# A change to a kernel

A Trainium2 kernel in raw Bass. Each change is traced through the code before it is run; then its result is given, and at the end why.

## The reference

~~~python
import numpy as np
import jax
import jax.numpy as jnp
def _softmax(x, axis=-1):
    return jax.nn.softmax(x, axis=axis)
def _gelu(x):
    return jax.nn.gelu(x, approximate=True)
def _silu(x):
    return jax.nn.silu(x)
def _sigmoid(x):
    return jax.nn.sigmoid(x)
def _layernorm(x, axis=-1, eps=1e-05):
    m = jnp.mean(x, axis=axis, keepdims=True)
    v = jnp.var(x, axis=axis, keepdims=True)
    return (x - m) / jnp.sqrt(v + eps)
def _scatter_add(tgt, idx, src, axis=0):
    return tgt.at[idx].add(src)
def _segment_sum(src, seg, n):
    return jax.ops.segment_sum(src, seg, n)
kernel_name = 'mk_xattn_ffn_d1_seqx_r8_773ff0'
def setup_inputs(seed: int=0):
    np.random.seed(seed)
    _w = jnp.asarray
    def _rec_inputs():
        import jax
        import jax.numpy as jnp
        _rk = jax.random.key(seed)
        x = -0.0002928 + 1 * jax.random.normal(jax.random.fold_in(_rk, 1), (8, 128, 128), jnp.float32)
        _lenS = 128 - jax.random.randint(jax.random.fold_in(_rk, 7), (8,), 0, max(1, 128 // 4) + 1, jnp.int32)
        _lenS2 = 128 - jax.random.randint(jax.random.fold_in(_rk, 8), (8,), 0, max(1, 128 // 4) + 1, jnp.int32)
        _ctx_1024P = jax.random.normal(jax.random.fold_in(_rk, 11), (8, 16, 128), jnp.float32)
        _ctx_1024c = jax.random.dirichlet(jax.random.fold_in(_rk, 511), 0.3 * jnp.ones((16,), jnp.float32), (8, 128))
        _ctx_1024t = jnp.einsum('bsk,bkd->bsd', _ctx_1024c, _ctx_1024P)
        _ctx_1024t = _ctx_1024t * jax.lax.rsqrt(jnp.mean(jnp.square(_ctx_1024t)) + 1e-12) * 0.953939
        ctx_1024 = -1.39393e-06 + 0.999914 * (_ctx_1024t + 0.3 * jax.random.normal(jax.random.fold_in(_rk, 611), (8, 128, 128), jnp.float32))
        return (x, ctx_1024)
    x, ctx_1024 = _rec_inputs()
    def _L0_xattn_setup():
        import jax, jax.numpy as jnp
        import numpy as np
        D_MODEL = 128
        NUM_HEADS = 16
        D_K = D_MODEL // NUM_HEADS
        key = jax.random.key(seed)
        ks = jax.random.split(key, 11)
        B, S, D = (2, 256, D_MODEL)
        s = 1.0 / np.sqrt(D)
        return {'query': jax.random.normal(ks[0], (B, S, D), jnp.float32), 'key': jax.random.normal(ks[1], (B, S, D), jnp.float32), 'value': jax.random.normal(ks[2], (B, S, D), jnp.float32), 'Wq': jax.random.normal(ks[3], (D, D), jnp.float32) * s, 'bq': jnp.zeros((D,), jnp.float32), 'Wk': jax.random.normal(ks[4], (D, D), jnp.float32) * s, 'bk': jnp.zeros((D,), jnp.float32), 'Wv': jax.random.normal(ks[5], (D, D), jnp.float32) * s, 'bv': jnp.zeros((D,), jnp.float32), 'Wo': jax.random.normal(ks[6], (D, D), jnp.float32) * s, 'bo': jnp.zeros((D,), jnp.float32)}
    _L0_xattn_all = _L0_xattn_setup()
    _L0_xattn_in = {k: v for k, v in _L0_xattn_all.items() if k in ('Wq', 'bq', 'Wk', 'bk', 'Wv', 'bv', 'Wo', 'bo')}
    del _L0_xattn_all
    def _L0_ffn_setup():
        import jax, jax.numpy as jnp
        import numpy as np
        E = 8
        K = 2
        C = 128
        F = 256
        EPS = 1e-05
        key = jax.random.key(seed)
        ks = jax.random.split(key, 6)
        x = jax.random.normal(ks[0], (2, 128, C), dtype=jnp.float32)
        ln_gamma = 1.0 + 0.02 * jax.random.normal(ks[1], (C,), dtype=jnp.float32)
        ln_beta = 0.02 * jax.random.normal(ks[2], (C,), dtype=jnp.float32)
        gate_w = jax.random.normal(ks[3], (E, C), dtype=jnp.float32) / np.sqrt(C)
        w1 = jax.random.normal(ks[4], (E, F, C), dtype=jnp.float32) / np.sqrt(C)
        w2 = jax.random.normal(ks[5], (E, C, F), dtype=jnp.float32) / np.sqrt(F)
        return {'x': x, 'ln_gamma': ln_gamma, 'ln_beta': ln_beta, 'gate_w': gate_w, 'w1': w1, 'w2': w2}
    _L0_ffn_all = _L0_ffn_setup()
    _L0_ffn_in = {k: v for k, v in _L0_ffn_all.items() if k in ('ln_gamma', 'ln_beta', 'gate_w', 'w1', 'w2')}
    del _L0_ffn_all
    return {'x': x, 'ctx_1024': ctx_1024, 'L0_xattn_Wq': _L0_xattn_in['Wq'], 'L0_xattn_bq': _L0_xattn_in['bq'], 'L0_xattn_Wk': _L0_xattn_in['Wk'], 'L0_xattn_bk': _L0_xattn_in['bk'], 'L0_xattn_Wv': _L0_xattn_in['Wv'], 'L0_xattn_bv': _L0_xattn_in['bv'], 'L0_xattn_Wo': _L0_xattn_in['Wo'], 'L0_xattn_bo': _L0_xattn_in['bo'], 'L0_ffn_ln_gamma': _L0_ffn_in['ln_gamma'], 'L0_ffn_ln_beta': _L0_ffn_in['ln_beta'], 'L0_ffn_gate_w': _L0_ffn_in['gate_w'], 'L0_ffn_w1': _L0_ffn_in['w1'], 'L0_ffn_w2': _L0_ffn_in['w2']}
def reference(x, ctx_1024, L0_xattn_Wq, L0_xattn_bq, L0_xattn_Wk, L0_xattn_bk, L0_xattn_Wv, L0_xattn_bv, L0_xattn_Wo, L0_xattn_bo, L0_ffn_ln_gamma, L0_ffn_ln_beta, L0_ffn_gate_w, L0_ffn_w1, L0_ffn_w2):
    import jax
    import jax.numpy as jnp
    def _L0_xattn_ref(query, key, value, Wq, bq, Wk, bk, Wv, bv, Wo, bo):
        import jax, jax.numpy as jnp
        import numpy as np
        D_MODEL = 128
        NUM_HEADS = 16
        D_K = D_MODEL // NUM_HEADS
        B, S, D = query.shape
        H, Dk = (NUM_HEADS, D_K)
        q = (query @ Wq + bq).reshape(B, S, H, Dk).transpose(0, 2, 1, 3)
        k = (key @ Wk + bk).reshape(B, S, H, Dk).transpose(0, 2, 1, 3)
        v = (value @ Wv + bv).reshape(B, S, H, Dk).transpose(0, 2, 1, 3)
        scores = jnp.einsum('bhqd,bhkd->bhqk', q, k) / jnp.sqrt(jnp.float32(Dk))
        attn = jax.nn.softmax(scores, axis=-1)
        out = jnp.einsum('bhqk,bhkd->bhqd', attn, v)
        out = out.transpose(0, 2, 1, 3).reshape(B, S, D)
        return out @ Wo + bo
    def _L0_ffn_ref(x, ln_gamma, ln_beta, gate_w, w1, w2):
        import jax, jax.numpy as jnp
        import numpy as np
        E = 8
        K = 2
        C = 128
        F = 256
        EPS = 1e-05
        B, T, Cc = x.shape
        xf = x.reshape(-1, Cc)
        mu = jnp.mean(xf, axis=-1, keepdims=True)
        var = jnp.var(xf, axis=-1, keepdims=True)
        rn = (xf - mu) * jax.lax.rsqrt(var + EPS) * ln_gamma + ln_beta
        logits = rn @ gate_w.T
        probs = jax.nn.softmax(logits, axis=-1)
        rw, sel = jax.lax.top_k(probs, K)
        comb = jnp.sum(jax.nn.one_hot(sel, E, dtype=xf.dtype) * rw[..., None], axis=1)
        h = jax.nn.gelu(jnp.einsum('nc,efc->enf', xf, w1), approximate=False)
        y = jnp.einsum('enf,ecf->enc', h, w2)
        out = jnp.einsum('enc,ne->nc', y, comb)
        return out.reshape(B, T, Cc)
    x = x + _L0_xattn_ref(_layernorm(x, axis=-1), ctx_1024, ctx_1024, L0_xattn_Wq, L0_xattn_bq, L0_xattn_Wk, L0_xattn_bk, L0_xattn_Wv, L0_xattn_bv, L0_xattn_Wo, L0_xattn_bo)
    x = x + _L0_ffn_ref(_layernorm(x, axis=-1), L0_ffn_ln_gamma, L0_ffn_ln_beta, L0_ffn_gate_w, L0_ffn_w1, L0_ffn_w2)
    return x
_drawn_inputs = setup_inputs
def setup_inputs(seed=0):
    import zlib
    import numpy as np
    out = dict(_drawn_inputs(seed))
    spreads = {'L0_xattn_bq': (0.0, 0.1),
     'L0_xattn_bk': (0.0, 2.0),
     'L0_xattn_bv': (0.0, 0.1),
     'L0_xattn_bo': (0.0, 0.1)}
    factors = {'L0_ffn_ln_gamma': 25.774, 'L0_ffn_ln_beta': 17.638}
    for name, (base, spread) in spreads.items():
        noise = np.random.default_rng([zlib.crc32(name.encode()), seed]).standard_normal(out[name].shape)
        drawn = base * np.exp(spread * noise) if base else spread * noise
        out[name] = jnp.asarray(drawn.astype(out[name].dtype))
    for name, factor in factors.items():
        out[name] = (out[name] * factor).astype(out[name].dtype)
    return out
~~~

## The kernel

This version passes the check below. Parts that the changes do not touch are left out, as marked.

~~~python
from contextlib import ExitStack
import concourse.bass as bass
from concourse import mybir
F32 = mybir.dt.float32
F32R = mybir.dt.float32r
BF16 = mybir.dt.bfloat16
I32 = mybir.dt.int32
ALU = mybir.AluOpType
ACT = mybir.ActivationFunctionType
AX_X = mybir.AxisListType.X
P = 128
B, S, D = 8, 128, 128
H, DK = 16, 8
G = H // 2
E, F = 8, 256
FH = F // P
EPS = 1e-5
# ... lines 18 to 20 left out
VW = DK + 1
WIN = 128
VCOLS = H * VW + WIN - VW
# ... lines 24 to 30 stand in the diff
        def sem(name):
# ... lines 32 to 48 stand in the diff
        k_part = sb("k_part", [P, 3, B * S], BF16)
        q_part = sb("q_part", [P, 3, B * S], BF16)
        rest = sb("rest", [P, 4, HALF * S])
        k_res = sb("k_res", [P, G, B, S], BF16)
        q_res = sb("q_res", [P, G, B, S], BF16)
        v_res = sb("v_res", [P, B, VCOLS])
# ... lines 55 to 60 left out
        prob = [sb(f"prob{h}", [P, 2, G // 2, S]) for h in range(2)]
        rden = sb("rden", [P, 2, H // 2])
        o_n = [sb(f"o_n{u}", [P, D]) for u in range(2)]
# ... lines 64 to 79 stand in the diff
        rk = sb("rk", [P, 2, B, E, E])
        rank = sb("rank", [P, B, E])
        comb = sb("comb", [P, B, E])
# ... lines 83 to 88 left out
        ps = ctx.enter_context(nc.psum_tensor("ps", [P, 8, 512], F32))
        ps_s = ps[:, 0:2, :].rearrange("p j (g n) -> p j g n", n=S)
        ps_t = ps[:, 2:4, :].rearrange("p j (g n) -> p j g n", n=S)
        ps_o = [ps[:, 4 + h, :] for h in range(2)]
        ps_a, ps_b = ps[:, 6, :], ps[:, 7, :]
# ... lines 94 to 104 stand in the diff
        proj_done = [sem(f"proj{n}_done") for n in range(4)]
        hi_done = [sem(f"hi{n}_done") for n in range(4)]
        rest_done = [sem(f"rest{n}_done") for n in range(4)]
        mid_done = [sem(f"mid{n}_done") for n in range(4)]
        lo_done = [sem(f"lo{n}_done") for n in range(4)]
        stack_k = [sem(f"stack_k{h}") for h in range(2)]
        stack_q = [sem(f"stack_q{h}") for h in range(2)]
        vproj_done, v_done = sem("vproj_done"), sem("v_done")
        v_in = [sem(f"v_in{u}") for u in range(2)]
        kst_done, qst_done = sem("kst_done"), sem("qst_done")
        row_in = [sem(f"row_in{u}") for u in range(2)]
        s_done, max_done, nmh_done, nm_done, nmT_done, nmT_sb = (
            sem(n) for n in ("s_done", "max_done", "nmh_done", "nm_done", "nmT_done", "nmT_sb"))
        t_done, p_done, av_done, rden_done, on_done = (
            sem(n) for n in ("t_done", "p_done", "av_done", "rden_done", "on_done"))
# ... lines 120 to 128 stand in the diff
        w2_in = [sem(f"w2_in{u}") for u in range(2)]
        w1h_done, w1l_done = sem("w1h_done"), sem("w1l_done")
        f1_done, gelu_done, f2_done, cw_done, acc_done = (
            sem(n) for n in ("f1_done", "gelu_done", "f2_done", "cw_done", "acc_done"))
        out_done = sem("out_done")
        block = ctx.enter_context(nc.Block())
        def after(eng, s, n):
            if not isinstance(n, int) or n > 0:
                eng.wait_ge(s, n)
        def both(t, c):
            return 2 * t + c
# ... lines 140 to 147 left out
                    step(B // 2 - 1, c, B - 2 + c)
            return run
# ... lines 150 to 163 stand in the diff
                        if seg_part[s] == want:
                            sp.wait_ge(s_ready, 1)
                            sp.wait_ge(fill, 1 + h)
                            dst = res[s:P:DK, :, HALF * h:HALF * (h + 1), :].rearrange("p g b n -> p g (b n)")
                            src = part[:, want, HALF * S * h:HALF * S * (h + 1)]
# ... lines 169 to 211 left out
        def _(pool):
            steps = [0]
            def chained(ins, t=None):
# ... lines 215 to 264 stand in the diff
        @block.scalar
        def _(act):
# ... lines 267 to 273 stand in the diff
                                     ACT.Identity).then_inc(mid_done[n], 1)
            def xnT_copy(h):
# ... lines 276 to 299 stand in the diff
                after(act, row_in[c % 2], 32 * (t + c // 2))
                nc.scalar.activation(nm_T[c % 2][:, :], ps_nm, ACT.Identity).then_inc(nmT_sb, 1)
            def oT_copy(t, c):
# ... lines 303 to 312 stand in the diff
                if b == 0:
                    act.wait_ge(in_kones, 32)
                after(act, t_done, 2 * both(t, c) - 2)
                nc.scalar.activation(k_st[c % 2][:, :, :], k_res[:, :, both(t, c), :], ACT.Identity)\
                    .then_inc(kst_done, 1)
# ... lines 318 to 339 stand in the diff
                k = 4 * t + n
                act.wait_ge(f1_done, k + 1)
# ... lines 342 to 350 left out
        def _(dve):
# ... lines 352 to 359 left out
            def normal(h):
                dve.wait_ge(rstd1_done, h + 1)
                for b in range(HALF * h, HALF * (h + 1)):
                    nc.vector.tensor_scalar(xn[:, b, :], x_all[:, b, :], mv1[:, b, 0:1], rs1[:, 1, b:b + 1],
                                            ALU.subtract, ALU.mult).then_inc(xn_done, 1)
# ... lines 365 to 371 stand in the diff
                nc.vector.tensor_tensor(part[:, 2, a], rest[:, n, :], part[:, 1, a], ALU.subtract)\
# ... lines 373 to 384 stand in the diff
                nc.vector.tensor_copy(q_st[c % 2][:, :, :], q_res[:, :, both(t, c), :]).then_inc(qst_done, 1)
            stats(0)
            normal(0)
            parts(0, 0, bk_sb, k_part, 0)
            stats(1)
            parts(1, 2, bq_sb, q_part, 0)
# ... lines 391 to 418 stand in the diff
                after(dve, nm_done, b - 1)
                nc.vector.tensor_reduce(mx[c % 2][:, :, 4 * h:4 * h + 4], ps_s, AX_X, ALU.max)\
                    .then_inc(max_done, 1)
            def minus(t, c):
                b = both(t, c)
                u = c % 2
                dve.wait_ge(max_done, 2 * b + 2)
                after(dve, nmT_done, b - 1)
                nc.vector.tensor_scalar(nm[u][:, :, 0, :], mx[u][:, :, :], -1.0, None, ALU.mult).then_inc(nmh_done, 1)
                dve.wait_ge(nmh_done, b + 1)
# ... lines 429 to 444 stand in the diff
                u = c % 2
                dve.wait_ge(op_done, b + 1)
                if c < 2 and isinstance(t, int):
                    dve.wait_ge(xb_done, 1)
                nc.vector.tensor_tensor(x_all[:, b, :], ps_op, x_all[:, b, :], ALU.add).then_inc(x1_done, 1)
                dve.wait_ge(xb_done, 1)
                dve.wait_ge(x1_done, b + 1)
                nc.vector.bn_stats(stats2[u][:, :], x_all[:, b, :]).then_inc(st2_done, 1)
# ... lines 453 to 501 stand in the diff
                after(dve, f1_done, CH * (e - 1))
# ... lines 503 to 512 left out
            def chained(ins):
                steps[0] += 1
                ins.then_inc(gate_step, 1)
                dve.wait_ge(gate_step, steps[0])
            def over_e(a):
                return a.rearrange("p (b o) -> p b o", o=1).broadcast_to([P, B, E])
# ... lines 519 to 532 stand in the diff
            dve.wait_ge(lexp_done, 1)
            chained(nc.vector.tensor_reduce(lsum[:, :], pr[:, :, :], AX_X, ALU.add))
# ... lines 535 to 537 left out
            for b in range(B):
                mine = prob_e[:, b, :].rearrange("p (e o) -> p e o", o=1).broadcast_to([P, E, E])
                their = prob_e[:, b, :].rearrange("p (o e) -> p o e", o=1).broadcast_to([P, E, E])
                nc.vector.tensor_tensor(rk[:, 0, b, :, :], their, mine, ALU.is_gt).then_inc(gate_step, 1)
# ... lines 542 to 548 stand in the diff
            chained(nc.vector.tensor_tensor(gt, gt, eq, ALU.add))
            chained(nc.vector.tensor_reduce(rank[:, :, :], rk[:, 0, :, :, :], AX_X, ALU.add))
# ... lines 551 to 560 left out
            def accumulate(t, n):
# ... lines 562 to 565 left out
                for i in range(4):
                    tile = 4 * ch + i
                    last = nc.vector.scalar_tensor_tensor(
# ... lines 569 to 581 left out
            experts(E // 2 - 1, False)
# ... lines 583 to 622 stand in the diff
                b = both(t, c)
# ... lines 624 to 628 left out
                for i in range(4):
                    for j in range(2):
                        last = nc.tensor.matmul(ps_s[:, j, i, :], q_st[u][rows64(j), 4 * h + i, :],
                                                k_st[u][rows64(j), 4 * h + i, :], start=True, stop=True)
                last.then_inc(s_done, 1)
            def scores_T(t, c, h):
# ... lines 635 to 639 left out
                for i in range(4):
                    for j in range(2):
                        last = nc.tensor.matmul(ps_t[:, j, i, :], k_st[u][rows64(j), 4 * h + i, :],
                                                q_st[u][rows64(j), 4 * h + i, :], start=True, stop=True)
                last.then_inc(t_done, 1)
            def minus_T(t, c, b):
# ... lines 646 to 683 stand in the diff
                    scores(t, c + 1, 1)
# ... lines 685 to 687 left out
                if b + 1 < B:
# ... lines 689 to 697 stand in the diff
                    scores(t, c + 2, 0)
            attention_steps(step)(pe)
            products(B // 2 - 1, 1, 1)
# ... lines 701 to 714 stand in the diff
                e = 2 * t + n // 2
# ... lines 716 to 718 left out
                for fh in range(FH):
                    w = slice(P * fh, P * fh + P)
                    for i, (l, r) in enumerate(((w1_lo, xf_hi), (w1_hi, xf_lo), (w1_hi, xf_hi))):
                        last = nc.tensor.matmul(ps[:, 2 * (n % 2) + fh, :], l[u][:, w], r[:, a],
                                                start=(i == 0), stop=(i == 2))
                last.then_inc(f1_done, 1)
            def second(t, n):
# ... lines 726 to 731 left out
                for i in range(4):
                    for fh in range(FH):
                        last = nc.tensor.matmul(ps[:, 4 + n % 2, 128 * i:128 * i + 128],
# ... lines 735 to 749 left out
def kernel(**inputs):
    import ml_dtypes
    import numpy as np
    import concourse.bacc as bacc
# ... lines 754 to 778 stand in the diff
    nc = bacc.Bacc("TRN2", target_bir_lowering=False, num_devices=1)
    args = {k: nc.dram_tensor(f"in_{k}", v.shape, mybir.dt.from_np(v.dtype), kind="ExternalInput").ap()
            for k, v in arrays.items()}
    out = nc.dram_tensor("out", (B, S, D), F32, kind="ExternalOutput").ap()
    build(nc, out=out, **args)
    r = run(nc, [{f"in_{k}": v for k, v in arrays.items()}], core_ids=[0])
    return r.results[0]["out"]
~~~

## The check

Each version is built for the chip and then run in the instruction-level simulator with its race detector on. The run must end, and the outputs must be finite and agree with the reference within bounds. A version can fail by a data race, a semaphore race, a deadlock, NaN or inf, wrong values, a read of memory that it has not written, or a refusal by the build. The simulator fills memory that was never written with NaN and refuses most reads of bytes that still belong to an earlier tile.

## Change 1, to the kernel above

~~~diff
--- before.py
+++ after.py
@@ -24,7 +24,7 @@
 HALF = 4
 CH = 2
 UNITS = E * CH
-def build(nc, x, ctxT, Wq, Wk, Wv, Wo, bq, bk, bv, bo, gamma, beta, gateT, w1T, w2T, ident, low, ones, out):
+def build(nc, x, ctxT, pack_k, pack_v, row, w1T, w2T, ones, out):
     with ExitStack() as ctx:
         def sb(name, shape, dt=F32):
             return ctx.enter_context(nc.sbuf_tensor(name, shape, dt))
@@ -32,17 +32,21 @@
             return ctx.enter_context(nc.semaphore(name))
         x_all = sb("x_all", [P, B, D])
         ctx_T = sb("ctx_T", [P, B * S])
-        wq_sb, wk_sb, wv_sb, wo_sb = (sb(n, [P, D]) for n in ("wq_sb", "wk_sb", "wv_sb", "wo_sb"))
-        bq_sb, bk_sb, gam_sb, bet_sb = (sb(n, [P, 1]) for n in ("bq_sb", "bk_sb", "gam_sb", "bet_sb"))
-        bv_sb, bo_sb = sb("bv_sb", [P, D]), sb("bo_sb", [P, D])
-        gate_sb = sb("gate_sb", [P, E])
-        id_sb = sb("id_sb", [P, P])
+        pk = sb("pk", [P, 3 * D + 4 + E])
+        wk_sb, wq_sb, id_sb = (pk[:, D * i:D * i + D] for i in range(3))
+        bk_sb, bq_sb, gam_sb, bet_sb = (pk[:, 3 * D + i:3 * D + i + 1] for i in range(4))
+        gate_sb = pk[:, 3 * D + 4:3 * D + 4 + E]
+        pv = sb("pv", [P, 2 * D])
+        wv_sb, wo_sb = pv[:, 0:D], pv[:, D:2 * D]
+        rw = sb("rw", [P, 2 * D + E * E])
+        bv_sb, bo_sb = rw[:, 0:D], rw[:, D:2 * D]
+        low_sb = rw[:, 2 * D:2 * D + E * E]
         id_bf = sb("id_bf", [P, P], BF16)
-        low_sb = sb("low_sb", [P, E, E])
         ones_mat = sb("ones_mat", [P, P])
         stats1 = sb("stats1", [P, B, 6])
         mv1 = sb("mv1", [P, B, 2])
-        consts = sb("consts", [P, 2, B])
+        consts = sb("consts", [P, 3, B])
+        warm = sb("warm", [P, 1])
         rs1 = sb("rs1", [P, 2, B])
         xn = sb("xn", [P, B, D])
         xn_T = sb("xn_T", [P, B * S])
@@ -64,16 +68,15 @@
         o_T = [sb(f"o_T{u}", [P, S]) for u in range(2)]
         stats2 = [sb(f"stats2{u}", [P, 6]) for u in range(2)]
         mv2 = [sb(f"mv2{u}", [P, 2]) for u in range(2)]
-        rs2 = [sb(f"rs2{u}", [P, 2, 1]) for u in range(2)]
+        rs2 = [sb(f"rs2{u}", [P, 4, 1]) for u in range(2)]
         xf = [sb(f"xf{u}", [P, D]) for u in range(2)]
+        xf_T = sb("xf_T", [P, B * S])
         stats3 = sb("stats3", [P, B, 6])
         mv3 = sb("mv3", [P, B, 2])
         rs3 = sb("rs3", [P, 2, B])
         xf_hi = sb("xf_hi", [P, B * S], F32R)
         xf_lo = sb("xf_lo", [P, B * S], F32R)
         gb = sb("gb", [P, 2, E])
-        g_hi, g_lo = sb("g_hi", [P, E], F32R), sb("g_lo", [P, E], F32R)
-        gsum = sb("gsum", [P, 2, E])
         lg = sb("lg", [P, 4, B, E])
         lmax, lsum, lrec = sb("lmax", [P, B]), sb("lsum", [P, B]), sb("lrec", [P, B])
         pr = sb("pr", [P, B, E])
@@ -94,11 +97,14 @@
         ps_nm = ps_a[0:4 * G, 0:S // 2].bitcast(BF16)
         ps_xT = ps_a[:, 128:256]
         ps_oT, ps_op = ps_b[:, 0:128], ps_b[:, 128:256]
+        ps_lg = ps_b[:, 256:256 + B * E]
+        ps_gs = ps_b[:, 384:384 + 2 * E]
         in_x = [sem(f"in_x{h}") for h in range(2)]
-        in_ctx, in_wk, in_wq, in_wv, in_wo = (sem(n) for n in ("in_ctx", "in_wk", "in_wq", "in_wv", "in_wo"))
-        in_misc, in_id, in_kones = sem("in_misc"), sem("in_id"), sem("in_kones")
+        in_ctx = [sem(f"in_ctx{h}") for h in range(2)]
+        in_pk, in_pv, in_rw = sem("in_pk"), sem("in_pv"), sem("in_rw")
+        in_kones = sem("in_kones")
         filled_c, filled_k, filled_q, filled_v, filled_1 = sem("filled_c"), sem("filled_k"), sem("filled_q"), sem("filled_v"), sem("filled_1")
-        id_ready = sem("id_ready")
+        id_ready, warm_done = sem("id_ready"), sem("warm_done")
         st1_done, mv1_done, rstd1_done, xn_done = sem("st1_done"), sem("mv1_done"), sem("rstd1_done"), sem("xn_done")
         pool_step = sem("pool_step")
         xnT_done, xnT_sb = sem("xnT_done"), sem("xnT_sb")
@@ -120,9 +126,8 @@
         oT_done, oT_sb, op_done, x1_done, st2_done, mv2_done, rstd2_done, xf_done, st3_done = (
             sem(n) for n in ("oT_done", "oT_sb", "op_done", "x1_done", "st2_done", "mv2_done", "rstd2_done",
                              "xf_done", "st3_done"))
-        xT_done, xhi_done, xlo_done, xb_done = sem("xT_done"), sem("xhi_done"), sem("xlo_done"), sem("xb_done")
-        gb_done, ghi_done, glo_done, gsum_mm, gsum_done = (
-            sem(n) for n in ("gb_done", "ghi_done", "glo_done", "gsum_mm", "gsum_done"))
+        xT_done, xT_sb, xhi_done, xlo_done, xb_done = sem("xT_done"), sem("xT_sb"), sem("xhi_done"), sem("xlo_done"), sem("xb_done")
+        gb_done = sem("gb_done")
         mv3_done, rstd3_done, lg_mm, gate_step, lexp_done, comb_done = (
             sem(n) for n in ("mv3_done", "rstd3_done", "lg_mm", "gate_step", "lexp_done", "comb_done"))
         w1_in = [sem(f"w1_in{u}") for u in range(2)]
@@ -150,14 +155,16 @@
         @block.sync
         def _(sp):
             x_v = x.rearrange("b s d -> s b d")
-            sp.dma_start(x_all[:, 0:HALF, :], x_v[:, 0:HALF, :]).then_inc(in_x[0], 16)
-            sp.dma_start(wk_sb[:, :], Wk).then_inc(in_wk, 16)
-            sp.dma_start(ctx_T[:, :], ctxT).then_inc(in_ctx, 16)
-            sp.dma_start(id_sb[:, :], ident).then_inc(in_id, 16)
-            sp.dma_start(bk_sb[:, :], bk).then_inc(in_wk, 16)
-            sp.dma_start(wq_sb[:, :], Wq).then_inc(in_wq, 16)
-            sp.dma_start(bq_sb[:, :], bq).then_inc(in_wq, 16)
-            sp.dma_start(x_all[:, HALF:B, :], x_v[:, HALF:B, :]).then_inc(in_x[1], 16)
+            for h in range(2):
+                a = slice(HALF * S * h, HALF * S * (h + 1))
+                sp.dma_start(x_all[:, HALF * h:HALF * (h + 1), :], x_v[:, HALF * h:HALF * (h + 1), :])\
+                    .then_inc(in_x[h], 16)
+                if h == 0:
+                    sp.dma_start(pk[:, :], pack_k).then_inc(in_pk, 16)
+                sp.dma_start(ctx_T[:, a], ctxT[:, a]).then_inc(in_ctx[h], 16)
+                if h == 0:
+                    sp.dma_start(pv[:, :], pack_v).then_inc(in_pv, 16)
+                    sp.dma_start(rw[:, :], row.broadcast_to([P, 2 * D + E * E])).then_inc(in_rw, 16)
             def segments(part, res, seg_part, h, hi, rst, lo, fill, done):
                 for want, (s_ready) in ((0, hi), (1, rst), (2, lo)):
                     for s in range(SEGS):
@@ -215,50 +222,64 @@
                 steps[0] += 1
                 ins.then_inc(pool_step, 1)
                 pool.wait_ge(pool_step, steps[0])
-            for i, value in enumerate((EPS, -0.5)):
+            for i, value in enumerate((EPS, -0.5, -1.0)):
                 nc.gpsimd.memset(consts[:, i, :], value).then_inc(filled_c, 1)
-            pool.wait_ge(filled_c, 2)
+            pool.wait_ge(filled_c, 3)
             nc.gpsimd.memset(q_res[:, :, 0:HALF, :].bitcast(I32), 0).then_inc(filled_q, 1)
-            nc.gpsimd.dma_start(wv_sb[:, :], Wv).then_inc(in_wv, 16)
-            nc.gpsimd.dma_start(bv_sb[:, :], bv.broadcast_to([P, D])).then_inc(in_wv, 16)
-            nc.gpsimd.dma_start(bo_sb[:, :], bo.broadcast_to([P, D])).then_inc(in_wo, 16)
-            nc.gpsimd.dma_start(wo_sb[:, :], Wo).then_inc(in_wo, 16)
             def inv_root(w, var, count):
                 n = w.shape[2]
                 count(nc.gpsimd.tensor_tensor(w[:, 0, :], var, consts[:, 0, 0:n], ALU.add))
                 return nc.gpsimd.tensor_tensor(w[:, 1, :], w[:, 0, :], consts[:, 1, 0:n], ALU.pow)
             def half1(w, h):
                 return w[:, :, HALF * h:HALF * (h + 1)]
-            for h in range(2):
+            def root1(h):
                 pool.wait_ge(mv1_done, HALF * (h + 1))
                 inv_root(half1(rs1, h), mv1[:, HALF * h:HALF * (h + 1), 1], chained).then_inc(rstd1_done, 1)
-                if h == 0:
-                    nc.gpsimd.memset(v_res[:, :, :], 1.0).then_inc(filled_v, 1)
-                    nc.gpsimd.memset(k_res[:, :, HALF:B, :].bitcast(I32), 0).then_inc(filled_k, 1)
-                    nc.gpsimd.memset(q_res[:, :, HALF:B, :].bitcast(I32), 0).then_inc(filled_q, 1)
-                    pool.wait_ge(filled_k, 2)
-                    for j in range(2):
-                        nc.gpsimd.dma_start(k_res[64 * j + 6:64 * j + 8, :, :, :], ones).then_inc(in_kones, 16)
-                    nc.gpsimd.memset(ones_mat[:, :], 1.0).then_inc(filled_1, 1)
-                    nc.gpsimd.dma_start(gam_sb[:, :], gamma).then_inc(in_misc, 16)
-                    nc.gpsimd.dma_start(bet_sb[:, :], beta).then_inc(in_misc, 16)
-                    nc.gpsimd.dma_start(gate_sb[:, :], gateT).then_inc(in_misc, 16)
-                    nc.gpsimd.dma_start(low_sb[:, :, :], low.broadcast_to([P, E, E])).then_inc(in_misc, 16)
+            root1(0)
+            nc.gpsimd.memset(v_res[:, 0:HALF, :], 1.0).then_inc(filled_v, 1)
+            nc.gpsimd.memset(k_res[:, :, HALF:B, :].bitcast(I32), 0).then_inc(filled_k, 1)
+            pool.wait_ge(filled_k, 2)
+            for j in range(2):
+                nc.gpsimd.dma_start(k_res[64 * j + 6:64 * j + 8, :, :, :], ones).then_inc(in_kones, 16)
+            root1(1)
+            nc.gpsimd.memset(q_res[:, :, HALF:B, :].bitcast(I32), 0).then_inc(filled_q, 1)
+            nc.gpsimd.memset(v_res[:, HALF:B, :], 1.0).then_inc(filled_v, 1)
+            nc.gpsimd.memset(ones_mat[:, :], 1.0).then_inc(filled_1, 1)
+            pool.wait_ge(xn_done, B)
+            pool.wait_ge(in_rw, 16)
+            nc.gpsimd.tensor_tensor(x_all[:, :, :], x_all[:, :, :],
+                                    bo_sb.rearrange("p (o d) -> p o d", o=1).broadcast_to([P, B, D]),
+                                    ALU.add).then_inc(xb_done, 1)
             base = steps[0]
-            CHAIN2 = 1
+            CHAIN2 = 3
             def root2(t, c):
                 u = c % 2
-                pool.wait_ge(mv2_done, both(t, c) + 1)
+                b = both(t, c)
+                pool.wait_ge(mv2_done, b + 1)
                 k = [0]
                 def count(ins):
                     k[0] += 1
                     ins.then_inc(pool_step, 1)
-                    pool.wait_ge(pool_step, both(t, c) * CHAIN2 + (base + k[0]))
-                inv_root(rs2[u], mv2[u][:, 1:2], count).then_inc(rstd2_done, 1)
+                    pool.wait_ge(pool_step, b * CHAIN2 + (base + k[0]))
+                after(pool, xf_done, b - 1)
+                count(inv_root(rs2[u], mv2[u][:, 1:2], count))
+                count(nc.gpsimd.tensor_tensor(rs2[u][:, 2, :], mv2[u][:, 0:1], consts[:, 2, 0:1], ALU.mult))
+                nc.gpsimd.tensor_tensor(rs2[u][:, 3, :], rs2[u][:, 2, :], rs2[u][:, 1, :], ALU.mult)\
+                    .then_inc(rstd2_done, 1)
                 assert k[0] == CHAIN2, k[0]
-            with pool.Fori(0, B // 2) as t:
+            def x_lo(t, c):
+                b = both(t, c)
+                pool.wait_ge(xT_sb, b + 1)
+                nc.gpsimd.tensor_tensor(xf_lo[:, bass.ds(b * S, S)], xf_T[:, bass.ds(b * S, S)], xf_hi[:, bass.ds(b * S, S)],
+                                        ALU.subtract).then_inc(xlo_done, 1)
+            for c in range(2):
+                root2(0, c)
+            with pool.Fori(1, B // 2) as t:
                 for c in range(2):
+                    x_lo(t, c - 2)
                     root2(t, c)
+            for c in range(2):
+                x_lo(B // 2 - 1, c)
             steps[0] = base + B * CHAIN2
             pool.wait_ge(mv3_done, B)
             inv_root(rs3, mv3[:, :, 1], chained).then_inc(rstd3_done, 1)
@@ -267,7 +288,7 @@
             def hi_part(n, bank, bias, part, h):
                 act.wait_ge(proj_done[n], 1)
                 nc.scalar.activation(part[:, 0, HALF * S * h:HALF * S * (h + 1)], ps[:, bank, :], ACT.Identity,
-                                     bias=bias[:, 0:1]).then_inc(hi_done[n], 1)
+                                     bias=bias).then_inc(hi_done[n], 1)
             def mid_part(n, part, h):
                 act.wait_ge(rest_done[n], 1)
                 nc.scalar.activation(part[:, 1, HALF * S * h:HALF * S * (h + 1)], rest[:, n, :],
@@ -276,24 +297,28 @@
                 act.wait_ge(xnT_done, h + 1)
                 nc.scalar.activation(xn_T[:, HALF * S * h:HALF * S * (h + 1)], ps[:, 1 + 4 * h, :],
                                      ACT.Identity).then_inc(xnT_sb, 1)
-            act.wait_ge(in_wk, 32)
+            act.wait_ge(filled_c, 1)
+            nc.scalar.activation(warm[:, :], consts[:, 0, 0:1], ACT.Exp).then_inc(warm_done, 1)
+            act.wait_ge(in_pk, 16)
             hi_part(0, 0, bk_sb, k_part, 0)
             mid_part(0, k_part, 0)
             xnT_copy(0)
-            act.wait_ge(in_wq, 32)
             hi_part(1, 2, bq_sb, q_part, 0)
+            hi_part(2, 4, bk_sb, k_part, 1)
             mid_part(1, q_part, 0)
-            hi_part(2, 4, bk_sb, k_part, 1)
             mid_part(2, k_part, 1)
             xnT_copy(1)
-            hi_part(3, 6, bq_sb, q_part, 1)
-            mid_part(3, q_part, 1)
             def exps(t, c, h):
                 b = both(t, c)
                 act.wait_ge(t_done, 2 * b + h + 1)
                 after(act, av_done, 2 * b + h - 1)
                 nc.scalar.activation(prob[h][:, :, :, :], ps_t, ACT.Exp, scale=float(DK) ** -0.5)\
                     .then_inc(p_done, 1)
+            def second_norm(t, c):
+                b = both(t, c)
+                act.wait_ge(rstd2_done, b + 1)
+                nc.scalar.activation(xf[c % 2][:, :], x_all[:, b, :], ACT.Identity, scale=rs2[c % 2][:, 1, :],
+                                     bias=rs2[c % 2][:, 3, :]).then_inc(xf_done, 1)
             def rows_out(t, c):
                 b = both(t, c)
                 act.wait_ge(nmT_done, b + 1)
@@ -303,10 +328,11 @@
                 b = both(t, c)
                 act.wait_ge(oT_done, b + 1)
                 nc.scalar.activation(o_T[c % 2][:, :], ps_oT, ACT.Identity).then_inc(oT_sb, 1)
-            def x_hi(t, c):
+            def x_T(t, c):
                 b = both(t, c)
                 act.wait_ge(xT_done, b + 1)
                 nc.scalar.activation(xf_hi[:, bass.ds(b * S, S)], ps_xT, ACT.Identity).then_inc(xhi_done, 1)
+                nc.scalar.activation(xf_T[:, bass.ds(b * S, S)], ps_xT, ACT.Identity).then_inc(xT_sb, 1)
             def k_copy(t, c, b):
                 if b % HALF == 0:
                     act.wait_ge(stack_k[b // HALF], 16 * SEGS)
@@ -318,22 +344,29 @@
             k_copy(0, 0, 0)
             k_copy(0, 1, 1)
             rows_out(0, 0)
+            hi_part(3, 5, bq_sb, q_part, 1)
+            mid_part(3, q_part, 1)
             act.wait_ge(stack_k[1], 16 * SEGS)
             def step(t, c, b):
                 exps(t, c, 0)
-                exps(t, c, 1)
-                if b + 2 < B:
-                    k_copy(t, c + 2, 1)
+                if b >= 2:
+                    second_norm(t, c - 2)
                 if b + 1 < B:
                     rows_out(t, c + 1)
                 if b >= 1:
                     oT_copy(t, c - 1)
+                exps(t, c, 1)
+                if b + 2 < B:
+                    k_copy(t, c + 2, 1)
                 if b >= 2:
-                    x_hi(t, c - 2)
+                    x_T(t, c - 2)
             attention_steps(step)(act)
-            oT_copy(B // 2 - 1, 1)
-            for c in range(2):
-                x_hi(B // 2 - 1, c)
+            last = B // 2 - 1
+            second_norm(last, 0)
+            oT_copy(last, 1)
+            x_T(last, 0)
+            second_norm(last, 1)
+            x_T(last, 1)
             act.wait_ge(gate_step, 7)
             nc.scalar.activation(pr[:, :, :], lg[:, 0, :, :], ACT.Exp).then_inc(lexp_done, 1)
             def gelu(t, n):
@@ -365,7 +398,7 @@
             def parts(n, bank, bias, part, h):
                 dve.wait_ge(hi_done[n], 1)
                 a = slice(HALF * S * h, HALF * S * (h + 1))
-                nc.vector.scalar_tensor_tensor(out=rest[:, n, :], in0=ps[:, bank, :], scalar=bias[:, 0:1],
+                nc.vector.scalar_tensor_tensor(out=rest[:, n, :], in0=ps[:, bank, :], scalar=bias,
                                                in1=part[:, 0, a], op0=ALU.add, op1=ALU.subtract)\
                     .then_inc(rest_done[n], 1)
                 dve.wait_ge(mid_done[n], 1)
@@ -373,12 +406,12 @@
                     .then_inc(lo_done[n], 1)
             def values(h):
                 dve.wait_ge(vproj_done, h + 1)
-                dve.wait_ge(filled_v, 1)
-                dve.wait_ge(in_wv, 32)
+                dve.wait_ge(filled_v, h + 1)
+                dve.wait_ge(in_rw, 16)
                 nc.vector.tensor_tensor(
                     v_res[:, HALF * h:HALF * (h + 1), 0:H * VW].rearrange("p b (h e) -> p b h e", e=VW)[:, :, :, 0:DK],
                     ps[:, 3 + 4 * h, :].rearrange("p (b h d) -> p b h d", b=HALF, d=DK),
-                    bv_sb[:, :].rearrange("p (o h d) -> p o h d", o=1, d=DK).broadcast_to([P, HALF, H, DK]),
+                    bv_sb.rearrange("p (o h d) -> p o h d", o=1, d=DK).broadcast_to([P, HALF, H, DK]),
                     ALU.add).then_inc(v_done, 1)
             def q_copy(t, c):
                 after(dve, t_done, 2 * both(t, c) - 2)
@@ -391,28 +424,13 @@
             values(0)
             normal(1)
             parts(2, 4, bk_sb, k_part, 1)
-            dve.wait_ge(in_id, 16)
-            nc.vector.tensor_copy(id_bf[:, :], id_sb[:, :]).then_inc(id_ready, 1)
+            dve.wait_ge(in_pk, 16)
+            nc.vector.tensor_copy(id_bf[:, :], id_sb).then_inc(id_ready, 1)
             dve.wait_ge(stack_q[0], 16 * SEGS)
             q_copy(0, 0)
             q_copy(0, 1)
-            parts(3, 6, bq_sb, q_part, 1)
-            values(1)
-            dve.wait_ge(in_wo, 32)
-            dve.wait_ge(xn_done, B)
-            nc.vector.tensor_tensor(x_all[:, :, :], x_all[:, :, :],
-                                    bo_sb[:, :].rearrange("p (o d) -> p o d", o=1).broadcast_to([P, B, D]),
-                                    ALU.add).then_inc(xb_done, 1)
-            dve.wait_ge(in_misc, 64)
-            nc.vector.tensor_scalar(gb[:, 0, :], gate_sb[:, :], gam_sb[:, 0:1], None, ALU.mult).then_inc(gb_done, 1)
-            nc.vector.tensor_scalar(gb[:, 1, :], gate_sb[:, :], bet_sb[:, 0:1], None, ALU.mult).then_inc(gb_done, 1)
-            dve.wait_ge(gb_done, 2)
-            nc.vector.tensor_copy(g_hi[:, :], gb[:, 0, :]).then_inc(ghi_done, 1)
-            dve.wait_ge(ghi_done, 1)
-            nc.vector.tensor_tensor(g_lo[:, :], gb[:, 0, :], g_hi[:, :], ALU.subtract).then_inc(glo_done, 1)
-            dve.wait_ge(gsum_mm, 1)
-            nc.vector.tensor_copy(gsum[:, :, :], ps_a[:, 384:384 + 2 * E].rearrange("p (a e) -> p a e", a=2))\
-                .then_inc(gsum_done, 1)
+            nc.vector.tensor_scalar(gb[:, 0, :], gate_sb, gam_sb, None, ALU.mult).then_inc(gb_done, 1)
+            nc.vector.tensor_scalar(gb[:, 1, :], gate_sb, bet_sb, None, ALU.mult).then_inc(gb_done, 1)
             def maxima(t, c, h):
                 b = both(t, c)
                 dve.wait_ge(s_done, 2 * b + h + 1)
@@ -429,16 +447,16 @@
                 nc.vector.scalar_tensor_tensor(out=nm[u][:, :, 1, :], in0=mx[u][:, :, :], scalar=-1.0,
                                                in1=nm[u][:, :, 0, :], op0=ALU.mult, op1=ALU.subtract)\
                     .then_inc(nm_done, 1)
-            def norm(t, c, h):
-                b = both(t, c)
-                dve.wait_ge(av_done, 2 * b + h + 1)
-                acc = ps_o[h][:, 0:8 * VW].rearrange("p (h e) -> p h e", e=VW)
-                after(dve, on_done, 2 * b + h - 1)
-                nc.vector.reciprocal(rden[:, h, :], acc[:, :, DK]).then_inc(rden_done, 1)
-                dve.wait_ge(rden_done, 2 * b + h + 1)
+            def norm(t, c):
+                b = both(t, c)
+                dve.wait_ge(av_done, 2 * b + 2)
+                acc = ps[:, 4:6, 0:8 * VW].rearrange("p a (h e) -> p a h e", e=VW)
+                after(dve, on_done, b)
+                nc.vector.reciprocal(rden[:, :, :], acc[:, :, :, DK]).then_inc(rden_done, 1)
+                dve.wait_ge(rden_done, b + 1)
                 nc.vector.tensor_tensor(
-                    o_n[c % 2][:, 64 * h:64 * h + 64].rearrange("p (h d) -> p h d", d=DK), acc[:, :, 0:DK],
-                    rden[:, h, :].rearrange("p (h o) -> p h o", o=1).broadcast_to([P, H // 2, DK]), ALU.mult)\
+                    o_n[c % 2][:, :].rearrange("p (a h d) -> p a h d", a=2, d=DK), acc[:, :, :, 0:DK],
+                    rden[:, :, :].rearrange("p a (h o) -> p a h o", o=1).broadcast_to([P, 2, H // 2, DK]), ALU.mult)\
                     .then_inc(on_done, 1)
             def residual(t, c):
                 b = both(t, c)
@@ -453,49 +471,38 @@
                 dve.wait_ge(xb_done, 1)
                 dve.wait_ge(st2_done, b + 1)
                 nc.vector.bn_aggr(mv2[u][:, :], stats2[u][:, :]).then_inc(mv2_done, 1)
-            def second_norm(t, c):
-                b = both(t, c)
-                u = c % 2
-                dve.wait_ge(rstd2_done, b + 1)
-                nc.vector.tensor_scalar(xf[u][:, :], x_all[:, b, :], mv2[u][:, 0:1], rs2[u][:, 1, :],
-                                        ALU.subtract, ALU.mult).then_inc(xf_done, 1)
+            def stats_xf(t, c):
+                b = both(t, c)
                 dve.wait_ge(xb_done, 1)
                 dve.wait_ge(xf_done, b + 1)
-                nc.vector.bn_stats(stats3[:, b, :], xf[u][:, :]).then_inc(st3_done, 1)
-            def x_lo(t, c):
-                b = both(t, c)
-                dve.wait_ge(xhi_done, b + 1)
-                nc.vector.tensor_tensor(xf_lo[:, bass.ds(b * S, S)], ps_xT, xf_hi[:, bass.ds(b * S, S)],
-                                        ALU.subtract).then_inc(xlo_done, 1)
+                nc.vector.bn_stats(stats3[:, b, :], xf[c % 2][:, :]).then_inc(st3_done, 1)
             maxima(0, 0, 0)
             maxima(0, 0, 1)
             minus(0, 0)
+            parts(3, 5, bq_sb, q_part, 1)
             maxima(0, 1, 0)
+            values(1)
             dve.wait_ge(stack_q[1], 16 * SEGS)
             def step(t, c, b):
                 if b + 1 < B:
                     maxima(t, c + 1, 1)
+                    minus(t, c + 1)
                 if b >= 1:
-                    norm(t, c - 1, 1)
-                if b + 1 < B:
-                    minus(t, c + 1)
-                norm(t, c, 0)
+                    norm(t, c - 1)
+                if b + 2 < B:
+                    q_copy(t, c + 2)
                 if b >= 2:
-                    second_norm(t, c - 2)
+                    stats_xf(t, c - 2)
                 if b >= 1:
                     residual(t, c - 1)
-                if b >= 2:
-                    x_lo(t, c - 2)
                 if b + 2 < B:
-                    q_copy(t, c + 2)
                     maxima(t, c + 2, 0)
             attention_steps(step)(dve)
-            norm(B // 2 - 1, 1, 1)
-            second_norm(B // 2 - 1, 0)
-            x_lo(B // 2 - 1, 0)
-            residual(B // 2 - 1, 1)
-            second_norm(B // 2 - 1, 1)
-            x_lo(B // 2 - 1, 1)
+            last = B // 2 - 1
+            norm(last, 1)
+            stats_xf(last, 0)
+            residual(last, 1)
+            stats_xf(last, 1)
             def weights_split(t, u):
                 e = 2 * t + u
                 dve.wait_ge(w1_in[u], 16 * (t + 1))
@@ -519,14 +526,13 @@
             def over_b(a):
                 return a.rearrange("p (o e) -> p o e", o=1).broadcast_to([P, B, E])
             dve.wait_ge(mv3_done, B)
-            dve.wait_ge(gsum_done, 1)
-            chained(nc.vector.tensor_tensor(lg[:, 1, :, :], mv3[:, :, 0:1].broadcast_to([P, B, E]), over_b(gsum[:, 0, :]), ALU.mult))
             dve.wait_ge(lg_mm, 1)
-            chained(nc.vector.tensor_tensor(lg[:, 2, :, :], ps[:, 7, 0:B * E].rearrange("p (b e) -> p b e", e=E),
+            chained(nc.vector.tensor_tensor(lg[:, 1, :, :], mv3[:, :, 0:1].broadcast_to([P, B, E]), over_b(ps_gs[:, 0:E]), ALU.mult))
+            chained(nc.vector.tensor_tensor(lg[:, 2, :, :], ps_lg.rearrange("p (b e) -> p b e", e=E),
                                             lg[:, 1, :, :], ALU.subtract))
             dve.wait_ge(rstd3_done, 1)
             chained(nc.vector.tensor_tensor(lg[:, 1, :, :], lg[:, 2, :, :], over_e(rs3[:, 1, :]), ALU.mult))
-            chained(nc.vector.tensor_tensor(lg[:, 2, :, :], lg[:, 1, :, :], over_b(gsum[:, 1, :]), ALU.add))
+            chained(nc.vector.tensor_tensor(lg[:, 2, :, :], lg[:, 1, :, :], over_b(ps_gs[:, E:2 * E]), ALU.add))
             chained(nc.vector.tensor_reduce(lmax[:, :], lg[:, 2, :, :], AX_X, ALU.max))
             chained(nc.vector.tensor_tensor(lg[:, 3, :, :], lg[:, 2, :, :], over_e(lmax[:, :]), ALU.subtract))
             chained(nc.vector.tensor_copy(lg[:, 0, :, :], lg[:, 3, :, :]))
@@ -542,7 +548,7 @@
                 nc.vector.tensor_tensor(rk[:, 1, b, :, :], their, mine, ALU.is_equal).then_inc(gate_step, 1)
             steps[0] += 2 * B
             dve.wait_ge(gate_step, steps[0])
-            low_b = low_sb[:, :, :].rearrange("p a b -> p (a b)").rearrange("p (o n) -> p o n", o=1).broadcast_to([P, B, E * E])
+            low_b = low_sb.rearrange("p (o n) -> p o n", o=1).broadcast_to([P, B, E * E])
             eq = rk[:, 1, :, :, :].rearrange("p b a c -> p b (a c)")
             gt = rk[:, 0, :, :, :].rearrange("p b a c -> p b (a c)")
             chained(nc.vector.tensor_tensor(eq, eq, low_b, ALU.mult))
@@ -583,40 +589,34 @@
         @block.tensor
         def _(pe):
             def proj(n, bank, w, src, h):
-                nc.tensor.matmul(ps[:, bank, :], w[:, :], src[:, HALF * S * h:HALF * S * (h + 1)],
+                nc.tensor.matmul(ps[:, bank, :], w, src[:, HALF * S * h:HALF * S * (h + 1)],
                                  start=True, stop=True).then_inc(proj_done[n], 1)
             def turn(h):
                 for b in range(HALF * h, HALF * (h + 1)):
                     pe.wait_ge(xn_done, b + 1)
                     i = b % HALF
-                    last = nc.tensor.transpose(ps[:, 1 + 4 * h, 128 * i:128 * i + 128], xn[:, b, :], id_sb[:, :])
+                    last = nc.tensor.transpose(ps[:, 1 + 4 * h, 128 * i:128 * i + 128], xn[:, b, :], id_sb)
                 last.then_inc(xnT_done, 1)
             def vproj(h):
                 for b in range(HALF * h, HALF * (h + 1)):
                     i = b % HALF
                     last = nc.tensor.matmul(ps[:, 3 + 4 * h, 128 * i:128 * i + 128], ctx_T[:, S * b:S * b + S],
-                                            wv_sb[:, :], start=True, stop=True)
+                                            wv_sb, start=True, stop=True)
                 last.then_inc(vproj_done, 1)
-            pe.wait_ge(in_wk, 32)
-            pe.wait_ge(in_ctx, 16)
+            pe.wait_ge(in_pk, 16)
+            pe.wait_ge(in_ctx[0], 16)
             proj(0, 0, wk_sb, ctx_T, 0)
-            pe.wait_ge(in_id, 16)
+            pe.wait_ge(in_pv, 16)
+            vproj(0)
             turn(0)
-            proj(2, 4, wk_sb, ctx_T, 1)
-            pe.wait_ge(in_wq, 32)
             pe.wait_ge(xnT_sb, 1)
             proj(1, 2, wq_sb, xn_T, 0)
-            pe.wait_ge(in_wv, 32)
-            vproj(0)
+            pe.wait_ge(in_ctx[1], 16)
+            proj(2, 4, wk_sb, ctx_T, 1)
+            vproj(1)
             turn(1)
-            vproj(1)
             pe.wait_ge(xnT_sb, 2)
-            proj(3, 6, wq_sb, xn_T, 1)
-            pe.wait_ge(lo_done[3], 1)
-            pe.wait_ge(glo_done, 1)
-            pe.wait_ge(filled_1, 1)
-            nc.tensor.matmul(ps_a[:, 384:384 + 2 * E], ones_mat[:, :], gb[:, :, :].rearrange("p a e -> p (a e)"),
-                             start=True, stop=True).then_inc(gsum_mm, 1)
+            proj(3, 5, wq_sb, xn_T, 1)
             def rows64(j):
                 return slice(64 * j, 64 * j + 64)
             def scores(t, c, h):
@@ -646,38 +646,38 @@
                 pe.wait_ge(nm_done, both(t, c) + 1)
                 nc.tensor.transpose(ps_nm, nm[c % 2][:, :, :, :].rearrange("p j a g -> p (j a g)"), id_bf[:, :])\
                     .then_inc(nmT_done, 1)
-            def products(t, c, h):
+            def products(t, c, h, between=None):
                 b = both(t, c)
                 pe.wait_ge(p_done, 2 * b + h + 1)
                 if h == 0:
                     pe.wait_ge(v_in[c % 2], 16 * (t + c // 2 + 1))
-                after(pe, on_done, 2 * b + h - 1)
+                if h == 0:
+                    after(pe, on_done, b)
                 for i in range(8):
+                    if h == 0 and i == 4 and between:
+                        between()
                     head = 8 * h + i
                     last = nc.tensor.matmul(ps_o[h][:, VW * i:VW * i + WIN], prob[h][:, head % 2, head // 2 % 4, :],
                                             v_st[c % 2][:, VW * head:VW * head + WIN], start=True, stop=True)
                 last.then_inc(av_done, 1)
             def out_T(t, c):
                 b = both(t, c)
-                pe.wait_ge(on_done, 2 * b + 2)
+                pe.wait_ge(on_done, b + 1)
                 after(pe, x1_done, b)
-                nc.tensor.transpose(ps_oT, o_n[c % 2][:, :], id_sb[:, :]).then_inc(oT_done, 1)
+                nc.tensor.transpose(ps_oT, o_n[c % 2][:, :], id_sb).then_inc(oT_done, 1)
             def out_proj(t, c):
                 pe.wait_ge(oT_sb, both(t, c) + 1)
-                nc.tensor.matmul(ps_op, o_T[c % 2][:, :], wo_sb[:, :], start=True, stop=True).then_inc(op_done, 1)
+                nc.tensor.matmul(ps_op, o_T[c % 2][:, :], wo_sb, start=True, stop=True).then_inc(op_done, 1)
             def turn_x(t, c, b):
                 pe.wait_ge(xf_done, both(t, c) + 1)
                 if b + 3 < B:
                     pe.wait_ge(nmT_sb, both(t, c) + 4)
-                nc.tensor.transpose(ps_xT, xf[c % 2][:, :], id_sb[:, :]).then_inc(xT_done, 1)
+                nc.tensor.transpose(ps_xT, xf[c % 2][:, :], id_sb).then_inc(xT_done, 1)
             scores(0, 0, 0)
             scores(0, 0, 1)
             pe.wait_ge(id_ready, 1)
-            pe.wait_ge(gsum_done, 1)
             minus_T(0, 0, 0)
-            pe.wait_ge(v_done, 2)
             scores(0, 1, 0)
-            pe.wait_ge(in_wo, 32)
             def step(t, c, b):
                 scores_T(t, c, 0)
                 if b + 1 < B:
@@ -689,9 +689,7 @@
                     minus_T(t, c + 1, b + 1)
                 if b >= 1:
                     out_T(t, c - 1)
-                products(t, c, 0)
-                if b >= 1:
-                    out_proj(t, c - 1)
+                products(t, c, 0, (lambda: out_proj(t, c - 1)) if b >= 1 else None)
                 if b >= 2:
                     turn_x(t, c - 2, b - 2)
                 if b + 2 < B:
@@ -701,14 +699,19 @@
             out_T(B // 2 - 1, 1)
             turn_x(B // 2 - 1, 0, B - 2)
             out_proj(B // 2 - 1, 1)
+            def logits(b):
+                pe.wait_ge(xT_sb, b + 1)
+                return nc.tensor.matmul(ps_lg[:, E * b:E * b + E], xf_T[:, S * b:S * b + S], gb[:, 0, :],
+                                        start=True, stop=True)
+            pe.wait_ge(x1_done, B)
+            pe.wait_ge(filled_1, 1)
+            pe.wait_ge(gb_done, 2)
+            nc.tensor.matmul(ps_gs, ones_mat[:, :], gb[:, :, :], start=True, stop=True)
+            for b in range(B - 1):
+                logits(b)
             turn_x(B // 2 - 1, 1, B - 1)
+            logits(B - 1).then_inc(lg_mm, 1)
             pe.wait_ge(xlo_done, B)
-            pe.wait_ge(x1_done, B)
-            for b in range(B):
-                a = slice(S * b, S * b + S)
-                for i, (l, r) in enumerate(((xf_lo, g_hi), (xf_hi, g_lo), (xf_hi, g_hi))):
-                    last = nc.tensor.matmul(ps[:, 7, E * b:E * b + E], l[:, a], r[:, :], start=(i == 0), stop=(i == 2))
-            last.then_inc(lg_mm, 1)
             def first(t, n):
                 k = 4 * t + n
                 u, ch = (n // 2) % 2, n % 2
@@ -754,25 +757,18 @@
     from concourse.bass_utils import run_bass_kernel_spmd as run
     a = {k: np.asarray(v) for k, v in inputs.items()}
     head_major = lambda w: w.reshape(w.shape[0], G, 2, DK).transpose(0, 2, 3, 1).reshape(w.shape[0], D)
-    i32 = np.arange(E)
     arrays = {
         "x": a["x"],
         "ctxT": a["ctx_1024"].reshape(B * S, D).T,
-        "Wq": head_major(a["L0_xattn_Wq"]),
-        "Wk": head_major(a["L0_xattn_Wk"]),
-        "Wv": a["L0_xattn_Wv"],
-        "Wo": a["L0_xattn_Wo"],
-        "bq": head_major(a["L0_xattn_bq"][None, :]).T,
-        "bk": head_major(a["L0_xattn_bk"][None, :]).T,
-        "bv": a["L0_xattn_bv"][None, :],
-        "bo": a["L0_xattn_bo"][None, :],
-        "gamma": a["L0_ffn_ln_gamma"][:, None],
-        "beta": a["L0_ffn_ln_beta"][:, None],
-        "gateT": a["L0_ffn_gate_w"].T,
+        "pack_k": np.concatenate([head_major(a["L0_xattn_Wk"]), head_major(a["L0_xattn_Wq"]),
+                                  np.eye(P, dtype=np.float32), head_major(a["L0_xattn_bk"][None, :]).T,
+                                  head_major(a["L0_xattn_bq"][None, :]).T, a["L0_ffn_ln_gamma"][:, None],
+                                  a["L0_ffn_ln_beta"][:, None], a["L0_ffn_gate_w"].T], axis=1),
+        "pack_v": np.concatenate([a["L0_xattn_Wv"], a["L0_xattn_Wo"]], axis=1),
+        "row": np.concatenate([a["L0_xattn_bv"], a["L0_xattn_bo"],
+                               np.tril(np.ones((E, E), np.float32), -1).reshape(-1)])[None, :],
         "w1T": a["L0_ffn_w1"].transpose(0, 2, 1),
         "w2T": a["L0_ffn_w2"].transpose(0, 2, 1).reshape(E, FH, P, D).transpose(0, 2, 1, 3),
-        "ident": np.eye(P, dtype=np.float32),
-        "low": np.tril(np.ones((E, E), np.float32), -1)[None, :, :],
         "ones": np.ones((2, B * G * S), np.float32).astype(ml_dtypes.bfloat16),
     }
     arrays = {k: np.ascontiguousarray(v) for k, v in arrays.items()}
~~~

### Trace

1. Hunks in order.
   - Signature and buffers: `pk`, `pv`, `rw` replace single tensors. `consts` gets a third row, `rs2` four rows. `xf_T` and `warm` are new; `g_hi`, `g_lo`, `gsum` go.
   - PSUM: `ps_lg` and `ps_gs` in bank 7. Semaphores: `in_ctx[h]`, `in_pk`, `in_pv`, `in_rw`, `xT_sb`.
   - SP: packed loads, context in halves.
   - Pool: fills reordered. It takes over the `bo` add, the bias chain (`CHAIN2 = 3`) and `x_lo`.
   - ACT: Exp warm-up, later `hi_part(3, 5, ...)`. It takes over `second_norm`; `x_T` writes two copies.
   - DVE: later `parts(3, 5)` and `values(1)`, one `norm` per step, `stats_xf`, gate from PSUM.
   - PE: new projection order, `proj(3, 5)`, several waits removed, one `on_done` per b, fp32 logits.
   - Host: packed arrays.

2. Packing. `pk` has 3·128+4+8 = 396 columns in the order Wk, Wq, eye, bk, bq, gamma, beta, gate, which matches the slices. `pv` is Wv, Wo. `row` is 128+128+64 = 320, and `low_sb` is the last 64. Readers: PE waits `in_pk` and `in_pv`; ACT waits `in_pk`; DVE waits `in_pk` before the id copy and `gb`, and `in_rw` in `values`; Pool waits `in_rw` before the `bo` add. In space the packs equal the old tensors (3888 bytes each way), so growth is about `xf_T`, 4 KiB. The total cannot be formed from the printed lines.

3. Prologue deadlock? PE runs proj0, vproj0, turn0 (`xn_done` 4), proj1 (`xnT_sb` 1), proj2, vproj1, turn1, proj3 (`xnT_sb` 2). ACT reaches `xnT_copy(0)` before `hi_part(1)`, and `hi_part(2)` needs proj2, which needs only copy 0 and `in_ctx[1]`. DVE `values(0)` needs `filled_v` 1, set after `root1(0)`. `normal(1)` needs `root1(1)`, whose `mv1_done` 8 comes from `stats(1)` earlier. `parts(3)` waits `hi_done[3]`, behind ACT's `rows_out(0, 0)`, which needs `nmT_done` 1 and so `minus(0, 0)`; that stands before `parts(3)` on DVE. No cycle in the printed lines. SP's order between stacks and rows is left out.

4. Removed waits and PSUM reuse. Old `lo_done[3]` and `v_done` 2 waits guarded banks.
   - Bank 5: `turn(1)` is read by `xnT_copy(1)`; proj3 waits `xnT_sb` 2. The first attention writer, `products(0,0,1)`, waits `p_done` 2. That exp follows `mid_part(3)` on ACT, which waited `rest_done[3]`, the last DVE read of bank 5.
   - Bank 3: `values(0)` precedes `minus(0,0)` on DVE; PE waits `nm_done` 1 before `scores_T`.
   - Bank 4: `parts(2)` precedes that too.
   - Bank 7: `values(1)` precedes the first `norm`; `out_T(0,0)` waits `on_done` 1.
   - Bank 6: proj3 no longer writes there.
   DVE being strict FIFO, these orders follow.

5. `norm` over banks 4 and 5. Input [P,2,8], `rden` [P,2,8], output [P,2,8,8], one PSUM tensor input. `products(b,0)` waits `on_done` b, which is norm(b-1); h=1 follows on PE, so both banks are free. Norm(b-1) waits `av_done` 2b. The left-out PE lines 685-687 must hold the b-1, h=1 product somewhere before, since `products(B // 2 - 1, 1, 1)` is the tail. Count 8 at the end matches `on_done` b+1 in `out_T(7)`.

6. Pool chain. `inv_root` counts the add (1), the pow is counted (2), the negation (3), and the last multiply carries `rstd2_done`: k = 3 equals `CHAIN2`. Bias is -mean·rstd, so the ACT form x·rstd + bias is right. Reuse of `rs2[u]`: root2(b) waits `xf_done` b-1, the ACT read for b-2. `mv2[u]` is rewritten by residual(b+2), after DVE's `stats_xf(b)` waited `xf_done` b+1, which follows Pool's read. Good for b=0 (no wait), 2 (`xf_done` 1) and 7 (6).

7. Does Pool's mix of `x_lo` and `root2` stall? At t=1, c=0: x_lo(0) waits `xT_sb` 1, produced by ACT at the end of step 2. That needs turn_x(0): `xf_done` 1 and `nmT_sb` 4, both earlier in ACT step 2 (`second_norm(0)`, `rows_out(3)`). Then root2(2) serves second_norm(2) in step 4. Middle: x_lo(3) in step 5, root2(5) needed in the step for b=7. Last: x_lo(5) in step 7, root2(7) before `second_norm(last, 1)`. All clear.

8. `xf[u]` reuse: second_norm(b) follows x_T(b-2) on ACT (so turn_x(b-2) is done), and `rstd2_done` b+1 follows residual(b), itself after stats_xf(b-2) on DVE. `x_all`: Pool's add waits `xn_done` 8, residual waits `xb_done`.

9. Bank 6 without DVE's `x_lo`: could `minus_T(b+4)` on PE hit ACT's two reads of `ps_xT` for b? x_T(b) ends ACT step b+2. exps(b+3,0) follows on ACT's strict FIFO. By the step's structure, the h=1 transposed scores of step b+3 can only stand in the unprinted 685-687, ahead of `minus_T(b+4)`; both halves fill `ps_t`, so they must follow exps(b+3,0). The actual wait is unprinted (635-639), though those lines are unchanged. `turn_x(b+1)` waits `xf_done` b+2, after x_T(b). This is the riskiest order.

10. x_lo reads `xf_hi` after `xT_sb`, not `xhi_done`. The second ACT copy follows the first in FIFO, and the Trainium skill's ScalarE queue is strict FIFO, so its completion covers the first.

11. Tail. PE: out_T(7), turn_x(6), out_proj(7). ACT: second_norm(6), oT_copy(7), x_T(6), second_norm(7), x_T(7). PE then waits `x1_done` 8, so bank 7 is quiet before `ps_gs` and `ps_lg`. Each logits matmul has start and stop, so the PSUM page's bit-clearing by a later first matmul harms nothing: no group stays open. DVE waits `lg_mm` before reading `ps_gs`; each instruction has one PSUM input. Chained steps before the ACT Exp: lg1, lg2, lg1, lg2, max, sub, copy = 7, matching `gate_step` 7.

12. The fp32 logits with `gb[:, 0, :]` replace a hi/lo split, so accuracy does not drop. The moving operand `gb[:, :, :]` is [P,2,8] against a 2-D 16-column output; element counts agree (16), but whether the builder wants equal ranks the Trainium skill does not say.

13. Weighing: no order, count or shape gives a certain fault. The riskiest new access is ACT's second read of `ps_xT` beside `minus_T`, closed by `exps(t, c, 0)` standing after `x_T` on ACT and gating PE's next transposed scores. The forecast is a pass, with doubt left for hidden lines and the 3-D matmul operand.

Verdict before the run: it passes the check (chance of passing: 77 in 100).

### Result

The version passed the check.

## Why change 1 passed

A near version gave wrong values:

~~~text
output 0 (8, 128, 128): relative error 1.582e-01 (under 2e-2 is asked for); farthest at (4, 24, 78): -3.7226638793945312 for -0.20446985960006714
~~~

From that version to this one:

~~~diff
--- before.py
+++ after.py
@@ -345,5 +345,5 @@
             k_copy(0, 1, 1)
             rows_out(0, 0)
-            hi_part(3, 6, bq_sb, q_part, 1)
+            hi_part(3, 5, bq_sb, q_part, 1)
             mid_part(3, q_part, 1)
             act.wait_ge(stack_k[1], 16 * SEGS)
@@ -480,5 +480,5 @@
             maxima(0, 0, 1)
             minus(0, 0)
-            parts(3, 6, bq_sb, q_part, 1)
+            parts(3, 5, bq_sb, q_part, 1)
             maxima(0, 1, 0)
             values(1)
@@ -617,5 +617,5 @@
             turn(1)
             pe.wait_ge(xnT_sb, 2)
-            proj(3, 6, wq_sb, xn_T, 1)
+            proj(3, 5, wq_sb, xn_T, 1)
             def rows64(j):
                 return slice(64 * j, 64 * j + 64)
~~~

The easiest break is where q's second half rests between its matmul and its late readers. ACT now runs `hi_part(3, 5, bq_sb, q_part, 1)` after `rows_out(0, 0)`, which waits for `nmT_done`. So `minus_T(0, 0, 0)` always writes `ps_nm` first, and `ps_nm` is `ps_a[0:4 * G, 0:S // 2]`: bank 6, partitions 0-31, fp32 columns 0-63.

`proj(3, 5, wq_sb, xn_T, 1)` uses bank 5 instead. Its earlier content, the turned `xn`, has been copied out, by `pe.wait_ge(xnT_sb, 2)`. The next writer there, `products` with h=1, waits for `p_done` 2. That exp stands behind `mid_part(3, q_part, 1)` on ACT, which waited for `rest_done[3]`, DVE's last read of q in that bank.

The near version kept 6 in all three calls. The transpose then replaced part of q before either reader. The semaphores order these accesses, so wrong values are the result and no race. Columns 0-63 of this half are batch 4, tokens 0-63; the message's farthest point, (4, 24, 78), lies there. The message names no instruction, but the bank number in these three calls is all that differs between the two versions.

The old kernel also used bank 6, protected by `pe.wait_ge(lo_done[3], 1)` and by `hi_part(3, 6, ...)` standing before `rows_out(0, 0)`. The deciding rule comes from the code: data in a bank may be overwritten only after its last reader.

On a chip. No chip run of this version is shown, and a pass in the simulator leaves that open.

The trace in hindsight. The forecast was right. Step 4 decided it: `xnT_sb` 2 before the write to bank 5, and `p_done` 2 behind `mid_part(3)` after it. Its "proj3 no longer writes there" is true of bank 6 but stops short: step 3 had already put `hi_part(3)` behind `nmT_done`, and the two together show why bank 6 is impossible. Step 13 placed the main risk elsewhere, at `ps_xT` beside `minus_T`. Step 9 rested on left-out waits, and step 5 on the unseen place of the h=1 products. The pass settles step 12's doubt: the build takes the 3-D moving operand.

To carry over. When a PSUM reader is moved later and the wait guarding its bank is removed, list every write to any view of that bank between producer and moved reader; a semaphore chain can force the overwrite first, giving wrong values without a race.
